# A change to a kernel

A Trainium2 kernel in raw Bass. Each change is traced through the code before it is run; then its result is given, and at the end why.

## The inputs

From the reference program:

~~~python
kernel_name = 'mk_prb_d2_jaxref_r4_9a1ab1'
~~~

The reference program's inputs, by name, type and shape:

~~~text
L0_attn_x: float32 [4, 1024, 256]
L0_attn_Wq: float32 [256, 256]
L0_attn_Wk: float32 [256, 256]
L0_attn_Wv: float32 [256, 256]
L0_ffn_Wr: float32 [256, 8]
L0_ffn_br: float32 [8]
L0_ffn_W1: float32 [8, 256, 1024]
L0_ffn_b1: float32 [8, 1024]
L0_ffn_W2: float32 [8, 1024, 256]
L0_ffn_b2: float32 [8, 256]
L1_attn_W_qkv: float32 [256, 768]
L1_attn_W_out: float32 [256, 256]
L1_ffn_W_r: float32 [256, 256]
L1_ffn_W_k: float32 [256, 256]
L1_ffn_W_v: float32 [256, 256]
L1_ffn_mu_r: float32 [256]
L1_ffn_mu_k: float32 [256]
~~~

## The kernel

This version passes the check below. Parts that the changes do not touch are left out, as marked.

~~~python
from contextlib import ExitStack
import concourse.bass as bass
from concourse import mybir
F32 = mybir.dt.float32
F32R = mybir.dt.float32r
BF16 = mybir.dt.bfloat16
I32 = mybir.dt.int32
U32 = mybir.dt.uint32
ALU = mybir.AluOpType
ACT = mybir.ActivationFunctionType
X = mybir.AxisListType.X
ds = bass.ds
# ... lines 13 to 15 left out
def hold(eng, semaphore, value, passed):
    eng.wait_ge(semaphore, value)
    eng.sem_inc(passed, 1)
class Shapes:
    def __init__(self, x, W1):
        self.B, self.T, self.D = x.shape
        self.E, _, self.H = W1.shape
        self.N = self.B * self.T
        self.DC = self.D // P
        self.HC = self.H // P
        self.BT = self.T // P
# ... lines 27 to 30 left out
        assert self.DC == 2 and self.B == 4 and self.MT % 2 == 1
# ... lines 32 to 51 left out
def norm_route_attend(nc, s, x, Wq, Wk, Wv, Wr, br, b1, W1, W2, xn_rows, dispatched):
    B, BT, NT, D, DC, E, K, T, M, MT = s.B, s.BT, s.NT, s.D, s.DC, s.E, s.K, s.T, s.M, s.MT
    ps = s.ps
    with ExitStack() as ctx:
        def sb(name, shape, dt=F32):
            return ctx.enter_context(nc.sbuf_tensor(name, shape, dt))
        def sem(name):
            return ctx.enter_context(nc.semaphore(name))
        xnT = sb("xnT", [P, DC, s.N])
        xn = s.raw[:, :].rearrange("p (u i d) -> p u i d", u=2, i=BT)
        xh, xl = sb("xh", [P, DC, T], F32R), sb("xl", [P, DC, T], F32R)
        qkh, qkl = sb("qkh", [P, 2, DC, T], F32R), sb("qkl", [P, 2, DC, T], F32R)
        vh, vl = sb("vh", [P, BT, D], F32R), sb("vl", [P, BT, D], F32R)
        wh, wl = sb("wh", [P, 3, DC, D], F32R), sb("wl", [P, 3, DC, D], F32R)
        prob = sb("prob", [P, 2, T])
# ... lines 67 to 73 left out
        lgT = sb("lgT", [E, 2, T])
# ... lines 75 to 86 left out
        x_loaded = [sem(f"x_loaded{b}") for b in range(B)]
        w_loaded, small_loaded = sem("w_loaded"), sem("small_loaded")
        const_ready, zero_ready, zero_filled = sem("const_ready"), sem("zero_ready"), sem("zero_filled")
        wh_ready, wl_ready = sem("wh_ready"), sem("wl_ready")
        b1_turned, b1_ready = sem("b1_turned"), sem("b1_ready")
        stats_done, mv_done, std_done, rstd_done, xn_ready = (sem(n) for n in (
            "stats_done", "mv_done", "std_done", "rstd_done", "xn_ready"))
        xn_stored = [sem(f"xn_stored{u}") for u in range(2)]
        turned, xnT_ready, lgT_mm, lgT_ready, lg_turned, lg_ready = (sem(n) for n in (
            "turned", "xnT_ready", "lgT_mm", "lgT_ready", "lg_turned", "lg_ready"))
        step, passed = sem("step"), sem("passed")
        centered, exp_done, picked, counted, routed = (sem(n) for n in (
            "centered", "exp_done", "picked", "counted", "routed"))
        row_loaded = [sem(f"row_loaded{u}") for u in range(4)]
        slot_staged = sem("slot_staged")
        scattered = [sem(f"scattered{u}") for u in range(4)]
        xh_ready, xl_ready, proj_mm, proj_hi, proj_lo = (sem(n) for n in (
            "xh_ready", "xl_ready", "proj_mm", "proj_hi", "proj_lo"))
        score_mm, max_done, prob_ready, prob_turned, pT_hi, pT_lo, pv_mm, inv_done, attended = (sem(n) for n in (
# ... lines 106 to 108 left out
        def sequences(eng, body):
            body(0, True, False)
            with eng.Fori(1, B - 1) as b:
                body(b, False, False)
            body(B - 1, False, True)
        ORDER = (7, 6, 5, 4, 3, 2, 1, 0)
        NPROJ = 2 * DC * (T // 512) + BT // 2
        block = ctx.enter_context(nc.Block())
        @block.sync
        def _(sp):
            xv = x.rearrange("b (i p) d -> b p i d", p=P)
            for b in range(B):
                sp.dma_start(s.x_acc[:, b * BT * D:(b + 1) * BT * D].rearrange("p (i d) -> p i d", d=D),
                             xv[b]).then_inc(x_loaded[b], 16)
                if b == 0:
# ... lines 124 to 126 left out
                    for n, w in enumerate((Wq, Wk, Wv)):
                        sp.dma_start(w3[:, n], w.rearrange("(c p) e -> p c e", p=P)).then_inc(w_loaded, 16)
            for b in range(B):
                sp.wait_ge(xn_ready, b + 1)
                sp.dma_start(xn_rows.rearrange("(b i p) d -> b p i d", b=B, p=P)[b], xn[:, b % 2]
# ... lines 132 to 136 left out
            for u in range(2):
                sp.wait_ge(xn_stored[u], 16 * (B // 2))
# ... lines 139 to 142 left out
            with sp.Fori(1, NT // 4) as g:
# ... lines 144 to 150 left out
        def _(pool):
            pool.memset(zero[:, :], 0.0).then_inc(zero_ready, 1)
            pool.memset(s.ident[:, :], 0.0).then_inc(const_ready, 1)
            pool.memset(ident_b[:, :], 0.0).then_inc(const_ready, 1)
            pool.memset(above[:, :], 0.0).then_inc(const_ready, 1)
            pool.memset(earlier[:, :], 1.0).then_inc(const_ready, 1)
            pool.memset(ones[:, :], 1.0).then_inc(const_ready, 1)
            pool.memset(s.eps[:, :], EPS).then_inc(const_ready, 1)
            pool.iota(tile_no[:, :], [[1, MT + 1]], base=0, channel_multiplier=0,
                      allow_small_or_imprecise_dtypes=True).then_inc(const_ready, 1)
            pool.iota(rank8[:, :], [[-1, E]], base=E, channel_multiplier=0,
                      allow_small_or_imprecise_dtypes=True).then_inc(const_ready, 1)
            pool.wait_ge(const_ready, 8)
            for m in (s.ident, ident_b):
                pool.affine_select(out=m[:, :], in_=m[:, :], compare_op=ALU.not_equal, fill=1.0, base=0,
                                   pattern=[[-1, P]], channel_multiplier=1).then_inc(const_ready, 1)
            pool.affine_select(out=above[:, :], in_=above[:, :], compare_op=ALU.is_ge, fill=MASKED, base=0,
                               pattern=[[-1, P]], channel_multiplier=1).then_inc(const_ready, 1)
            pool.affine_select(out=earlier[:, :], in_=earlier[:, :], compare_op=ALU.is_gt, fill=0.0, base=0,
                               pattern=[[1, P]], channel_multiplier=-1).then_inc(const_ready, 1)
            pool.wait_ge(routed, 1)
            pool.wait_ge(zero_filled, 16)
            def scatter(t, u, turn):
                if turn is not None:
                    hold(pool, scattered[u], 16 * K * turn, passed)
                pool.tensor_copy(slot_now[:, u, :], s.slots[:, ds(K * t, K)]).then_inc(slot_staged, 1)
                hold(pool, slot_staged, t + 1, passed)
                hold(pool, row_loaded[u], 16 if turn is None else 16 * turn + 16, passed)
# ... lines 179 to 183 left out
            with pool.Fori(1, NT // 4) as g:
# ... lines 185 to 189 left out
        def _(pe):
            pe.wait_ge(const_ready, 12)
            pe.wait_ge(small_loaded, 48)
            pe.transpose(ps[:, 7, 0:E * s.HC], b1r[:, :], s.ident[0:E * s.HC, 0:E * s.HC]).then_inc(b1_turned, 1)
            def turn_tokens(b):
                pe.wait_ge(xn_ready, b + 1)
                for q in range(4):
                    c, half = q // 2, q % 2
                    if b > 0:
                        pe.wait_ge(xnT_ready, 4 * b - 3 + q)
# ... lines 200 to 202 left out
                    mm.then_inc(turned, 1)
            def route(b):
                pe.wait_ge(xnT_ready, 4 * b + 4)
                if b > 0:
                    pe.wait_ge(lgT_ready, b)
                for half in range(2):
                    for c in range(DC):
                        at = b * T + half * 512
                        mm = pe.matmul(ps[0:E, 4 + half, :], wr[:, c, :], xnT[:, c, at:at + 512],
# ... lines 212 to 221 left out
            for n in range(B + 2):
                if n < B:
                    turn_tokens(n)
                if 0 < n <= B:
# ... lines 226 to 257 left out
            def attend(b, first, last):
# ... lines 259 to 273 left out
                def turn(a):
                    pe.wait_ge(prob_ready, BT * b + a + 1)
                    if a > 0:
                        pe.wait_ge(pT_lo, BT * b + a)
                    for j in range(ORDER[a] + 1):
                        mm = pe.transpose(ps[:, 4 + j // 4, (j % 4) * P:(j % 4 + 1) * P],
                                          prob[:, a % 2, j * P:(j + 1) * P], s.ident[:, :])
                    mm.then_inc(prob_turned, 1)
# ... lines 282 to 290 left out
                for a in range(BT):
                    if a + 1 < BT:
                        scores(a + 1)
                    turn(a)
                    if 0 < a < BT - 1:
                        values(a - 1)
                if not last:
# ... lines 298 to 301 left out
                if not last:
# ... lines 303 to 305 left out
        def _(act):
            act.wait_ge(b1_turned, 1)
            act.activation(s.b1T[:, :], ps[:, 7, 0:E * s.HC], ACT.Copy).then_inc(b1_ready, 1)
            act.wait_ge(const_ready, 12)
# ... lines 310 to 317 left out
            for n in range(B + 2):
                if n + 1 < B:
                    deviation(n + 1)
                if n < B:
                    for q in range(4):
                        act.wait_ge(turned, 4 * n + q + 1)
                        at = n * T + q % 2 * 512
                        act.activation(xnT[:, q // 2, at:at + 512], ps[:, q, :], ACT.Copy).then_inc(xnT_ready, 1)
                if 0 < n <= B:
# ... lines 327 to 335 left out
                if n == 2:
                    act.activation(xh[:, :, :], xnT[:, :, 0:T], ACT.Copy).then_inc(xh_ready, 1)
# ... lines 338 to 350 left out
            def attend(b, first, last):
# ... lines 352 to 365 left out
                for a in range(BT):
                    if a + 1 < BT:
                        softmax(a + 1)
                    if a == 4 and not last:
                        act.activation(xh[:, :, :], xnT[:, :, ds((b + 1) * T, T)], ACT.Copy).then_inc(xh_ready, 1)
                    turned_hi(a)
                if not last:
# ... lines 373 to 375 left out
        def _(dve):
            V = nc.vector
            dve.sem_inc(attended, 2)
            dve.wait_ge(const_ready, 12)
# ... lines 380 to 388 left out
            def normalize(b):
# ... lines 390 to 393 left out
                if b >= 2:
                    dve.wait_ge(turned, 4 * (b - 1))
                    dve.wait_ge(xn_stored[b % 2], 16)
                for i in range(BT):
                    t = b * BT + i
                    op = V.tensor_scalar(xn[:, b % 2, i, :], x_tile(t), mv[:, t, 0:1], rstd[:, t:t + 1],
                                         ALU.subtract, ALU.mult)
# ... lines 401 to 403 left out
            V.tensor_tensor(wl[:, :, :, :], w3[:, :, :, :], wh[:, :, :, :].bitcast(F32), ALU.subtract
                            ).then_inc(wl_ready, 1)
            for b in range(B):
                normalize(b)
                if b + 1 < B:
                    statistics(b + 1)
            dve.wait_ge(xh_ready, 1)
            V.tensor_tensor(xl[:, :, :], xnT[:, :, 0:T], xh[:, :, :].bitcast(F32), ALU.subtract).then_inc(xl_ready, 1)
# ... lines 412 to 420 left out
            def project_lo(b, results):
                for n in results:
                    dve.wait_ge(proj_hi, NPROJ * b + n + 1)
                    if n < 8:
                        at = (slice(None), n // 4, n // 2 % 2, slice(n % 2 * 512, (n % 2 + 1) * 512))
                        V.scalar_tensor_tensor(qkl[at], ps[:, n % 4, :], D ** -0.5 if n < 4 else 1.0,
                                               qkh[at].bitcast(F32), ALU.mult, ALU.subtract).then_inc(proj_lo, 1)
                    else:
                        at = (slice(None), slice(2 * (n - 8), 2 * (n - 8) + 2), slice(None))
                        V.tensor_tensor(vl[at], ps[:, n % 4, :].rearrange("p (j d) -> p j d", j=2),
                                        vh[at].bitcast(F32), ALU.subtract).then_inc(proj_lo, 1)
            lg = logits[:, :].rearrange("p (t e) -> p t e", e=E)
            dve.wait_ge(lg_ready, B)
            dve.wait_ge(turned, 4 * B)
            for u in range(2):
                dve.wait_ge(xn_stored[u], 16 * (B // 2))
            then(V.tensor_reduce(col[:, 0, :], lg, X, ALU.max))
            V.tensor_tensor(R[0], lg, per_tile(col[:, 0, :]), ALU.subtract).then_inc(centered, 1)
            dve.wait_ge(exp_done, 1)
            then(V.tensor_reduce(col[:, 1, :], R[1], X, ALU.add))
            then(V.reciprocal(col[:, 2, :], col[:, 1, :]))
            then(V.tensor_tensor(R[2], R[1], per_tile(col[:, 2, :]), ALU.mult))
            def pick(p, best, one_hot, scratch, key):
                then(V.tensor_reduce(best, p, X, ALU.max))
                then(V.tensor_tensor(scratch, p, per_tile(best), ALU.is_equal))
                then(V.tensor_tensor(scratch, scratch, per_expert(rank8[:, :]), ALU.mult))
# ... lines 447 to 451 left out
            then(V.scalar_tensor_tensor(R[1], R[3], -4.0, R[2], ALU.mult, ALU.add))
            pick(R[1], col[:, 5, :], R[4], R[0], col[:, 4, :])
            V.tensor_tensor(R[6], R[3], R[4], ALU.add).then_inc(picked, 1)
            project_lo(0, range(5, 8))
            then(V.tensor_tensor(col[:, 6, :], col[:, 3, :], col[:, 5, :], ALU.add))
            then(V.reciprocal(col[:, 7, :], col[:, 6, :]))
            gv = s.gates[:, :].rearrange("p (t k) -> p t k", k=K)
            then(V.tensor_tensor(gv[:, :, 0], col[:, 3, :], col[:, 7, :], ALU.mult))
            then(V.tensor_tensor(gv[:, :, 1], col[:, 5, :], col[:, 7, :], ALU.mult))
# ... lines 461 to 465 left out
            def rank():
                total = R[8]
                for e in range(E):
                    op = V.tensor_tensor_scan(R[5][:, :, e], col[:, 0, :], total[:, :, e], 0.0, ALU.mult, ALU.add)
                then(op)
                then(V.tensor_tensor(R[7], R[5], total, ALU.subtract))
            def place_experts():
                then(V.tensor_scalar(expert_int[:, :], R[5][:, NT - 1, :], float(M - 1), None, ALU.add))
# ... lines 474 to 476 left out
                then(V.tensor_tensor_scan(expert_row[:, 2, :], expert_row[:, 1, :], expert_row[:, 0, :], 0.0,
                                          ALU.mult, ALU.add))
                then(V.tensor_tensor(expert_row[:, 3, :], expert_row[:, 2, :], expert_row[:, 0, :], ALU.subtract))
                then(V.tensor_scalar(expert_row[:, 4, :], expert_row[:, 3, :], float(M), None, ALU.mult))
            def place_tokens():
                then(V.tensor_tensor(R[7], R[7], per_expert(expert_row[:, 4, :]), ALU.add))
                then(V.tensor_tensor(R[7], R[7], R[9], ALU.add))
                sv = s.slots[:, :].rearrange("p (t k) -> p t k", k=K)
                for k in range(K):
                    then(V.tensor_tensor(R[0], R[7], R[3 + k], ALU.mult))
                    then(V.tensor_reduce(col[:, 1, :], R[0], X, ALU.add))
                    then(V.tensor_copy(sv[:, :, k], col[:, 1, :]))
            def tiles_of_experts():
                then(V.tensor_tensor(cmp[:, :, :], tile_no[:, :].unsqueeze(2).to_broadcast([P, MT + 1, E - 1]),
                                     expert_row[:, 2, 0:E - 1].unsqueeze(1).to_broadcast([P, MT + 1, E - 1]), ALU.is_ge))
                then(V.tensor_reduce(cnt[:, :], cmp[:, :, :], X, ALU.add))
                V.tensor_copy(s.tile_expert[:, :], cnt[:, :]).then_inc(routed, 1)
            def attend(b, first, last):
# ... lines 495 to 500 left out
                def turned_lo(a):
                    dve.wait_ge(pT_hi, BT * b + a + 1)
                    n = ORDER[a] + 1
                    V.tensor_tensor(pTl[:, a % 2, 0:n, :].rearrange("p j q -> p (j q)"),
                                    ps[:, 4:6, :].rearrange("p h k -> p (h k)")[:, 0:n * P],
                                    pTh[:, a % 2, 0:n, :].rearrange("p j q -> p (j q)").bitcast(F32),
                                    ALU.subtract).then_inc(pT_lo, 1)
                def add_attention(a):
# ... lines 509 to 512 left out
                    V.scalar_tensor_tensor(x_tile(b * BT + i), ps[:, 6 + a % 2, 0:D], row_inv[:, i:i + 1],
                                           x_tile(b * BT + i), ALU.mult, ALU.add).then_inc(attended, 1)
                row_max(0)
                for a in range(BT):
                    if a + 1 < BT:
                        row_max(a + 1)
                    if first and a < 4:
                        (rank, place_experts, place_tokens, tiles_of_experts)[a]()
                    if a == 5 and not last:
                        dve.wait_ge(xh_ready, b + 2)
                        V.tensor_tensor(xl[:, :, :], xnT[:, :, ds((b + 1) * T, T)], xh[:, :, :].bitcast(F32),
                                        ALU.subtract).then_inc(xl_ready, 1)
                    turned_lo(a)
                    if 0 < a < BT - 1:
                        add_attention(a - 1)
                if not last:
# ... lines 529 to 531 left out
                if not last:
                    project_lo(b + 1, range(8, NPROJ))
            sequences(dve, attend)
def experts(nc, s, W1, W2, b2, dispatched, expert_out):
    D, DC, E, H, HC, M, MT = s.D, s.DC, s.E, s.H, s.HC, s.M, s.MT
# ... lines 537 to 539 left out
    with ExitStack() as ctx:
        def sb(name, shape, dt=F32):
            return ctx.enter_context(nc.sbuf_tensor(name, shape, dt))
        def sem(name):
            return ctx.enter_context(nc.semaphore(name))
# ... lines 545 to 555 left out
        b2_loaded, passed = sem("b2_loaded"), sem("passed")
        rows_loaded = [sem(f"rows_loaded{u}") for u in range(2)]
        w1_loaded = [s.raw_loaded[0], sem("w1_loaded_odd")]
        w2_loaded = [s.raw_loaded[1], sem("w2_loaded_odd")]
        y_stored = [sem(f"y_stored{u}") for u in range(2)]
        w1_hi, w1_lo, w2_hi, w2_lo = sem("w1_hi"), sem("w1_lo"), sem("w2_hi"), sem("w2_lo")
        rows_turned, xT_hi, xT_lo = sem("rows_turned"), sem("xT_hi"), sem("xT_lo")
        up_mm, relu_done, h_hi, h_lo, down_mm, y_done = (sem(n) for n in (
            "up_mm", "relu_done", "h_hi", "h_lo", "down_mm", "y_done"))
        def tiles(eng, body):
            body(0, 0)
            body(0, 1)
            with eng.Fori(1, MT // 2) as g:
                body(g, 0)
                body(g, 1)
            body(MT // 2, 0)
# ... lines 572 to 575 left out
        def first(g):
            return isinstance(g, int) and g == 0
        def expert_of(eng, g, u):
            return eng.value_load(s.tile_expert[0:1, ds(2 * g + u, 1)], min_val=0, max_val=E - 1)
        block = ctx.enter_context(nc.Block())
        @block.sync
        def _(sp):
            def load(g, u):
                j = 2 * g + u
                e = expert_of(sp, g, u)
                if not first(g):
# ... lines 587 to 589 left out
                if not first(g):
# ... lines 591 to 597 left out
            tiles(sp, load)
        @block.gpsimd
        def _(pool):
# ... lines 601 to 610 left out
            def body(g, u):
                if not is_last(g, u):
                    ng, nu = following(g, u)
                    hold(pool, w2_loaded[nu], 16 * ng + 16, passed)
                    if not (isinstance(g, int) and 2 * g + u == 0):
                        hold(pool, down_mm, 2 * g + u, passed)
                    for q in range(NQ):
                        split(ng, nu, q)
                store(g, u)
            tiles(pool, body)
# ... lines 621 to 623 left out
        def _(pe):
# ... lines 625 to 636 left out
            def body(g, u):
                j = 2 * g + u
                pe.wait_ge(xT_lo, j + 1)
                for q in range(NQ):
                    pe.wait_ge(w1_lo, NQ * j + q + 1)
                    for k in (2 * q, 2 * q + 1):
                        for c in range(DC):
                            ws = slice(k * P, (k + 1) * P)
                            mm = three(ps[:, q, (k % 2) * M:(k % 2 + 1) * M], w1h[:, u, c, ws], w1l[:, u, c, ws],
                                       xTh[:, c, :], xTl[:, c, :], c == 0, c == DC - 1)
                    mm.then_inc(up_mm, 1)
                if not is_last(g, u):
                    turn_rows(*following(g, u))
                if not (isinstance(g, int) and j == 0):
                    pe.wait_ge(y_done, j)
                for k in range(HC):
                    if k % 2 == 0:
                        pe.wait_ge(h_lo, NQ * j + k // 2 + 1)
                        pe.wait_ge(w2_lo, NQ * j + k // 2 + 1)
                    for part in range(MS):
                        bank = 5 if part else 4
                        rs = slice(part * P, (part + 1) * P)
                        mm = three(ps[:, bank, 0:D], hh[:, k, rs], hl[:, k, rs], w2h[:, u, k, :], w2l[:, u, k, :],
                                   k == 0, k == HC - 1)
                mm.then_inc(down_mm, 1)
            tiles(pe, body)
        @block.scalar
        def _(act):
# ... lines 665 to 675 left out
            def body(g, u):
                j = 2 * g + u
                e = expert_of(act, g, u)
                ng, nu = following(g, u)
                for q in range(NQ):
                    act.wait_ge(up_mm, NQ * j + q + 1)
                    for k in (2 * q, 2 * q + 1):
                        op = act.activation(h32[:, k, :], ps[:, q, (k % 2) * M:(k % 2 + 1) * M], ACT.Relu,
                                            bias=s.b1T[:, ds(e * HC + k, 1)])
                    op.then_inc(relu_done, 1)
                    act.wait_ge(relu_done, NQ * j + q + 1)
                    act.activation(hh[:, 2 * q:2 * q + 2, :], h32[:, 2 * q:2 * q + 2, :], ACT.Copy).then_inc(h_hi, 1)
                    if not is_last(g, u) and q > 0:
                        if q == 1:
                            act.wait_ge(w1_loaded[nu], 16 * ng + 16)
                        if q == NQ - 1:
                            turned_hi(ng, nu)
                        split(ng, nu, q - 1)
                if not is_last(g, u):
                    split(ng, nu, NQ - 1)
            tiles(act, body)
        @block.vector
        def _(dve):
            V = nc.vector
            def split1(g, u, q):
                dve.wait_ge(w1_hi, NQ * (2 * g + u) + q + 1)
                cols = slice(q * H // NQ, (q + 1) * H // NQ)
                V.tensor_tensor(w1l[:, u, :, cols], w1raw[u][:, :, cols], w1h[:, u, :, cols].bitcast(F32),
                                ALU.subtract).then_inc(w1_lo, 1)
            def split2(g, u, q):
                dve.wait_ge(w2_hi, NQ * (2 * g + u) + q + 1)
                ks = slice(2 * q, 2 * q + 2)
                V.tensor_tensor(w2l[:, u, ks], w2raw[u][:, ks], w2h[:, u, ks].bitcast(F32), ALU.subtract
                                ).then_inc(w2_lo, 1)
            def turned_lo(g, u):
                dve.wait_ge(xT_hi, 2 * g + u + 1)
                V.tensor_tensor(xTl[:, :, :], ps[:, 6, :].rearrange("p (c m) -> p c m", c=DC),
                                xTh[:, :, :].bitcast(F32), ALU.subtract).then_inc(xT_lo, 1)
            for q in range(NQ):
                split1(0, 0, q)
            turned_lo(0, 0)
# ... lines 717 to 719 left out
            def body(g, u):
                j = 2 * g + u
                e = expert_of(dve, g, u)
                ng, nu = following(g, u)
                for q in range(NQ):
                    dve.wait_ge(h_hi, NQ * j + q + 1)
                    at = (slice(None), slice(2 * q, 2 * q + 2), slice(None))
                    V.tensor_tensor(hl[at], h32[at], hh[at].bitcast(F32), ALU.subtract).then_inc(h_lo, 1)
                    if not is_last(g, u) and q > 0:
                        if q == NQ - 1:
                            turned_lo(ng, nu)
                        split1(ng, nu, q - 1)
                        if q > 1:
                            split2(ng, nu, q - 2)
                if not is_last(g, u):
                    split2(ng, nu, NQ - 2)
                    split1(ng, nu, NQ - 1)
                    split2(ng, nu, NQ - 1)
                dve.wait_ge(down_mm, j + 1)
                if not first(g):
                    dve.wait_ge(y_stored[u], 16 * g)
                for part in range(MS):
                    op = V.tensor_tensor(y[:, u, part, :], ps[:, 4 + part, 0:D], b2all[:, ds(e * D, D)], ALU.add)
                op.then_inc(y_done, 1)
            tiles(dve, body)
def combine_and_layer1(nc, s, expert_out, W_qkv, W_out, W_r, W_k, W_v, mu_r, mu_k, rope_cos, rope_sin, out):
    B, BT, D, DC, T, K = s.B, s.BT, s.D, s.DC, s.T, s.K
    HD = rope_cos.shape[1]
    HP = P // HD
    NG = BT // 2
    LOADS = 2 + 3 + 2 * DC + 2
    HB = T // 2
    ps = s.ps
    with ExitStack() as ctx:
        def sb(name, shape, dt=F32):
            return ctx.enter_context(nc.sbuf_tensor(name, shape, dt))
        def sem(name):
            return ctx.enter_context(nc.semaphore(name))
# ... lines 758 to 763 left out
        xnT = sb("xnT1", [P, DC, T + 1])
        step_T = sb("step_T", [P, DC, T])
        xrT, xkT = sb("xrT", [P, DC, T]), sb("xkT", [P, DC, T])
# ... lines 767 to 769 left out
        oT = sb("oT", [P, DC, T])
        qT, act_k = xkT, step_T
# ... lines 772 to 780 left out
        xh, xl = sb("xh1", [P, DC, T], F32R), sb("xl1", [P, DC, T], F32R)
        wT = sb("wT", [P, 3, DC, D])
        mu = sb("mu", [P, 2, DC])
        cos, sin = sb("cos", [P, BT, HD]), sb("sin", [P, BT, HD])
        den = sb("den", [P, 2, 2, DC, HP])
        loaded, const_ready, weights_turned, weights_ready, passed = (sem(n) for n in (
            "loaded", "const_ready1", "weights_turned", "weights_ready", "passed1"))
        slot_staged, first_added, combined = sem("slot_staged1"), sem("first_added"), sem("combined")
# ... lines 789 to 795 stand in the diff
        qT_mm, qT_ready, kv_mm, kv_ready, v_mm, gated = (sem(n) for n in (
            "qT_mm", "qT_ready", "kv_mm", "kv_ready", "v_mm", "gated"))
        nd_mm, den_clipped, den_inv, att_ready, att_turned, oT_ready = (sem(n) for n in (
            "nd_mm", "den_clipped", "den_inv", "att_ready", "att_turned", "oT_ready"))
        wh_ready, wl_ready, xh_ready, xl_ready = (sem(n) for n in ("wh_ready1", "wl_ready1", "xh_ready1", "xl_ready1"))
        out_mm, out_added, final, stored = (sem(n) for n in ("out_mm", "out_added", "final", "stored"))
        def x_tile(t, n=1):
            return s.x_acc[:, ds(t * D, n * D)]
# ... lines 804 to 812 stand in the diff
            def feature_rows(w):
                return w.rearrange("(c p) e -> p c e", p=P)
            sp.dma_start(wqkv[:, :, :], feature_rows(W_qkv)).then_inc(loaded, 16)
            sp.dma_start(wout[:, :, :], feature_rows(W_out)).then_inc(loaded, 16)
            for n, w in enumerate((W_r, W_k, W_v)):
                sp.dma_start(wraw[:, n], feature_rows(w)).then_inc(loaded, 16)
            for n, m in enumerate((mu_r, mu_k)):
                for c in range(DC):
                    sp.dma_start(mu[:, n, c:c + 1], m[c * P:(c + 1) * P].rearrange("(p a) -> p a", a=1)
# ... lines 822 to 824 left out
            with sp.Fori(0, B) as b:
                sp.wait_ge(final, NG * b + NG)
                sp.dma_start(out.rearrange("b (i p) d -> b p i d", p=P)[b],
                             x_tile(b * BT, BT).rearrange("p (i d) -> p i d", d=D)).then_inc(stored, 16)
# ... lines 829 to 836 stand in the diff
                    pool.tensor_copy(slot_now[:, i, :], s.slots[:, K * t:K * t + K]).then_inc(slot_staged, 1)
                    pool.wait_ge(slot_staged, t + 1)
                    for k in range(K):
# ... lines 840 to 846 stand in the diff
            heads = same_head[:, :].rearrange("p (h f) -> p h f", f=HD)
            pool.wait_ge(const_ready, 3)
            pool.affine_select(out=heads, in_=heads, compare_op=ALU.is_ge, fill=0.0, base=0,
                               pattern=[[-HD, HP], [0, HD]], channel_multiplier=1).then_inc(const_ready, 1)
            pool.wait_ge(const_ready, 4)
            pool.affine_select(out=heads, in_=heads, compare_op=ALU.is_gt, fill=0.0, base=HD,
# ... lines 853 to 863 stand in the diff
                    for half in range(2):
                        to = slice(half * HD // 2, (half + 1) * HD // 2)
                        fro = slice((1 - half) * HD // 2, (2 - half) * HD // 2)
                        table = sin[:, 2 * n:2 * n + 2, to].unsqueeze(2).to_broadcast([P, 2, 2 * D // HD, HD // 2])
                        op = pool.tensor_tensor(dst[:, :, :, to], src[:, :, :, fro], table, ALU.mult)
                    op.then_inc(rotated, 1)
            def finish(b):
                for n in range(NG):
                    pool.wait_ge(out_added, NG * b + n + 1 + NG)
                    pool.tensor_tensor(x_tile(b * BT + 2 * n, 2), x_tile(b * BT + 2 * n, 2),
                                       gate[:, 2 * n:2 * n + 2, :].rearrange("p j d -> p (j d)"), ALU.add
                                       ).then_inc(final, 1)
            pool.wait_ge(loaded, 16 * LOADS)
            for b in range(B):
                rotate(b)
                for ahead in ((1, 2) if b == 0 else (b + 2,)):
                    if ahead < B:
                        gather(ahead)
                finish(b)
        @block.tensor
        def _(pe):
# ... lines 885 to 892 left out
            def turn(b, half):
                for c in range(DC):
                    q = 2 * half + c
                    if c == 0:
                        hold(pe, xn_ready, 2 * b + half + 1, passed)
                    for i in range(4):
                        mm = pe.transpose(ps[:, q, i * P:(i + 1) * P], xn[:, half * 4 + i, c * P:(c + 1) * P],
                                          s.ident[:, :])
                    mm.then_inc(turned, 1)
            def product(dst, lhsT, rhs):
                pe.matmul(dst, lhsT(0), rhs(0), start=True, stop=False)
                return pe.matmul(dst, lhsT(1), rhs(1), start=False, stop=True)
            def product_of_parts(dst, ah, al, bh, bl):
                for c in range(DC):
                    pe.matmul(dst, ah(c), bh(c), start=(c == 0), stop=False)
                    pe.matmul(dst, ah(c), bl(c), start=False, stop=False)
                    mm = pe.matmul(dst, al(c), bh(c), start=False, stop=(c == DC - 1))
                return mm
            def tile_of(i):
# ... lines 912 to 922 stand in the diff
                        i = 2 * n + j
                        ah, al = (lambda c: xh[:, c, tile_of(i)]), (lambda c: xl[:, c, tile_of(i)])
                        product_of_parts(ps[:, (4 + 3 * n + j) % 8, :], ah, al,
                                         lambda c: wqkvh[:, c, 0:2 * D], lambda c: wqkvl[:, c, 0:2 * D])
# ... lines 927 to 938 stand in the diff
                        mm = product(ps[:, 4 + n, j * D:(j + 1) * D], lambda c: xrT[:, c, tile_of(2 * n + j)],
                                     lambda c: wT[:, 0, c, :])
                    mm.then_inc(r_mm, 1)
# ... lines 942 to 973 left out
                for h in range(2):
# ... lines 975 to 981 left out
                    if h and not last:
                        turn(b + 1, 0)
# ... lines 984 to 986 left out
                            mm = product(ps[:, 4 + n, j * D:(j + 1) * D], lambda c: oT[:, c, tile_of(2 * n + j)],
                                         lambda c: wout[:, c, :])
                        mm.then_inc(out_mm, 1)
# ... lines 990 to 996 stand in the diff
            act.wait_ge(loaded, 16 * LOADS)
            act.activation(wqkvh[:, :, :], wqkv[:, :, :], ACT.Copy).then_inc(wh_ready, 1)
# ... lines 999 to 1005 stand in the diff
                    act.wait_ge(mv_done, 2 * b + h + 1)
                    at = slice(4 * h, 4 * h + 4)
                    act.activation(std[:, at], mv[:, at, 1], ACT.Sqrt, bias=s.eps[:, 0:1]).then_inc(std_done, 1)
                    act.wait_ge(shift_done, 2 * b + h + 1)
                    for i in range(4 * h, 4 * h + 4):
                        op = act.activation(xn[:, i, :], x_tile(b * BT + i), ACT.Identity, bias=shift[:, i:i + 1],
                                            scale=rstd[:, i:i + 1])
                    op.then_inc(xn_ready, 1)
            def turned_out(b, halves):
                for q in range(2 * halves[0], 2 * halves[-1] + 2):
                    act.wait_ge(turned, 4 * b + q + 1)
                    h, c = q // 2, q % 2
                    act.activation(xnT[:, c, 1 + h * HB:1 + (h + 1) * HB], ps[:, q, :], ACT.Copy
                                   ).then_inc(xnT_ready, 1)
# ... lines 1020 to 1029 stand in the diff
                for n in range(NG):
                    act.wait_ge(qkv_mm, NG * b + n + 1)
                    act.wait_ge(feat_done, NG * b + n + 1)
                    for j in range(2):
                        bank = ps[:, (4 + 3 * n + j) % 8, :]
                        act.activation(qk[:, n % 2, j, 0:D], bank[:, 0:D], ACT.Copy, scale=HD ** -0.5)
                        act.activation(qk[:, n % 2, j, D:2 * D], bank[:, D:2 * D], ACT.Copy)
# ... lines 1037 to 1042 stand in the diff
                for n in range(4):
                    act.wait_ge(k_mm, 4 * b + n + 1)
                    m, h = n // 2, n % 2
                    act.activation(act_k[:, m, h * HB:(h + 1) * HB], ps[:, n, :], ACT.Relu).then_inc(k_out, 1)
                act.wait_ge(rotated, NG * b + NG)
                for n in range(NG):
                    act.wait_ge(r_mm, NG * b + n + 1)
                    act.activation(gate[:, 2 * n:2 * n + 2, :], pair_of_tiles(ps[:, 4 + n, :]), ACT.Sigmoid
                                   ).then_inc(gate_ready, 1)
                for n in range(4):
                    act.wait_ge(qT_mm, 4 * b + n + 1)
                    c, h = n // 2, n % 2
                    act.activation(qT[:, c, h * HB:(h + 1) * HB], ps[:, n, :], ACT.Copy).then_inc(qT_ready, 1)
                if not last:
                    normed(b + 1, [0, 1])
                for m in range(4):
                    h, c = m // 2, m % 2
# ... lines 1060 to 1066 stand in the diff
        def _(dve):
            V = nc.vector
            dve.sem_inc(feat_done, 2)
            dve.sem_inc(out_added, NG)
            def turned_lo(b, halves):
                for q in range(2 * halves[0], 2 * halves[-1] + 2):
                    dve.wait_ge(xh_ready, 4 * b + q + 1)
                    h, c = q // 2, q % 2
                    V.tensor_tensor(xl[:, c, h * HB:(h + 1) * HB], xnT[:, c, 1 + h * HB:1 + (h + 1) * HB],
                                    xh[:, c, h * HB:(h + 1) * HB].bitcast(F32), ALU.subtract).then_inc(xl_ready, 1)
            def combine(b, halves):
                for h in halves:
                    half = range(4 * h, 4 * h + 4)
                    for k in range(K):
                        for i in half:
                            t = b * BT + i
                            if k == 0:
                                dve.wait_ge(gathered[i], 16 * K * (b + 1))
                            op = V.scalar_tensor_tensor(x_tile(t), picked_rows[:, i, k, :],
                                                        s.gates[:, ds(K * t + k, 1)], x_tile(t), ALU.mult, ALU.add)
                        if k == 0:
                            op.then_inc(first_added, 1)
                            dve.wait_ge(first_added, 2 * b + h + 1)
                    op.then_inc(combined, 1)
                    hold(dve, combined, 2 * b + h + 1, passed)
                    for i in half:
                        op = V.bn_stats(stats[:, i, :], x_tile(b * BT + i))
                    op.then_inc(stats_done, 1)
                    hold(dve, stats_done, 2 * b + h + 1, passed)
                    for i in half:
                        op = V.bn_aggr(mv[:, i, :], stats[:, i, :])
                    op.then_inc(mv_done, 1)
                    at = slice(4 * h, 4 * h + 4)
                    dve.wait_ge(std_done, 2 * b + h + 1)
                    V.reciprocal(rstd[:, at], std[:, at]).then_inc(rstd_done, 1)
                    dve.wait_ge(rstd_done, 2 * b + h + 1)
                    V.scalar_tensor_tensor(shift[:, at], mv[:, at, 0], -1.0, rstd[:, at], ALU.mult, ALU.mult
                                           ).then_inc(shift_done, 1)
            combine(0, [0])
            dve.wait_ge(wh_ready, 1)
            V.tensor_tensor(wqkvl[:, :, :], wqkv[:, :, :], wqkvh[:, :, :].bitcast(F32), ALU.subtract
# ... lines 1108 to 1123 stand in the diff
                                    qk[:, n % 2].rearrange("p j (h f) -> p j h f", f=HD),
                                    cos[:, 2 * n:2 * n + 2, :].unsqueeze(2).to_broadcast([P, 2, 2 * D // HD, HD]),
                                    ALU.mult).then_inc(straight_done, 1)
                    dve.wait_ge(straight_done, NG * b + n + 1)
                    dve.wait_ge(rotated, NG * b + n + 1)
# ... lines 1129 to 1134 stand in the diff
                for n in range(4):
                    dve.wait_ge(k_out, 4 * b + n + 1)
                    m, h = n // 2, n % 2
# ... lines 1138 to 1149 stand in the diff
                    V.tensor_tensor(at, pair_of_tiles(ps[:, (6 + n) % 8, :]), at, ALU.mult).then_inc(gated, 1)
                for n in range(NG):
                    dve.wait_ge(nd_mm, NG * b + n + 1)
                    two = slice((2 + 2 * n) % 8, (2 + 2 * n) % 8 + 2)
# ... lines 1154 to 1157 left out
                    dve.wait_ge(den_inv, NG * b + n + 1)
                    for j in range(2):
                        op = V.tensor_tensor(att[:, 2 * n + j, :].rearrange("p (c h f) -> p c h f", c=DC, f=HD),
                                             nd[:, j, :, 0:P].rearrange("p c (h f) -> p c h f", f=HD),
# ... lines 1162 to 1172 stand in the diff
def build(nc, t, out):
    s = Shapes(t["L0_attn_x"], t["L0_ffn_W1"])
    xn_rows = nc.dram_tensor("xn_rows", [s.N, s.D], F32, kind="Internal").ap()
    dispatched = nc.dram_tensor("dispatched", [s.MT * s.M, s.D], F32, kind="Internal").ap()
# ... lines 1177 to 1191 left out
def _rope_tables(T, D):
# ... lines 1193 to 1195 left out
    freqs = (_np.arange(T, dtype=_np.float32)[:, None] * inv.astype(_np.float32)[None, :]).astype(_np.float32)
# ... lines 1197 to 1199 left out
def kernel(**inputs):
# ... lines 1201 to 1204 left out
    _, T, D = inputs["L0_attn_x"].shape
    cos, sin = _rope_tables(T, D)
# ... lines 1207 to 1215 left out
~~~

## The check

Each version is built for the chip and then run in the instruction-level simulator with its race detector on. The run must end, and the outputs must be finite and agree with the reference within bounds. A version can fail by a data race, a semaphore race, a deadlock, NaN or inf, wrong values, a read of memory that it has not written, or a refusal by the build. The simulator fills memory that was never written with NaN and refuses most reads of bytes that still belong to an earlier tile.

## Change 1, to the kernel above

~~~diff
--- before.py
+++ after.py
@@ -789,7 +789,8 @@
         gathered = [sem(f"gathered{u}") for u in range(BT)]
         stats_done, mv_done, std_done, rstd_done, shift_done, xn_ready = (sem(n) for n in (
             "stats_done1", "mv_done1", "std_done1", "rstd_done1", "shift_done1", "xn_ready1"))
-        turned, xnT_ready, step_ready, mixed = sem("turned1"), sem("xnT_ready1"), sem("step_ready"), sem("mixed")
+        turned, xnT_ready, step_ready = sem("turned1"), sem("xnT_ready1"), sem("step_ready")
+        k_mixed, r_mixed = sem("k_mixed"), sem("r_mixed")
         qkv_mm, qkv_out, rotated, straight_done, summed, clipped, exp_done, feat_done = (sem(n) for n in (
             "qkv_mm", "qkv_out", "rotated", "straight_done", "summed", "clipped", "exp_done1", "feat_done"))
         k_mm, k_out, squared, r_mm, gate_ready = (sem(n) for n in ("k_mm", "k_out", "squared", "r_mm", "gate_ready"))
@@ -804,9 +805,12 @@
         def pair_of_tiles(bank):
             return bank.rearrange("p (j d) -> p j d", j=2)
         def sequences(eng, body):
-            with eng.Fori(0, B - 1) as b:
-                body(b, False)
-            body(B - 1, True)
+            body(0, True, False)
+            with eng.Fori(1, B - 1) as b:
+                body(b, False, False)
+            body(B - 1, False, True)
+        def step_at(first):
+            return 2 if first else 0
         block = ctx.enter_context(nc.Block())
         @block.sync
         def _(sp):
@@ -829,8 +833,8 @@
             sp.wait_ge(stored, 16 * B)
         @block.gpsimd
         def _(pool):
-            def gather(b):
-                for i in range(BT):
+            def gather(b, tiles=range(BT)):
+                for i in tiles:
                     t = b * BT + i
                     if b > 0 and i % 4 == 0:
                         pool.wait_ge(combined, 2 * (b - 1) + i // 4 + 1)
@@ -840,7 +844,7 @@
                         pool.indirect_dma_start(out=picked_rows[:, i, k, :], out_offset=None, in_=expert_out,
                                                 in_offset=bass.IndirectOffsetOnAxis(ap=slot_now[:, i, k:k + 1], axis=0)
                                                 ).then_inc(gathered[i], 16)
-            gather(0)
+            gather(0, range(BT // 2))
             pool.memset(same_head[:, :], 1.0).then_inc(const_ready, 1)
             pool.memset(xnT[:, :, 0:1], 0.0).then_inc(const_ready, 1)
             pool.memset(v1[:, :, :, P:P + 1], 1.0).then_inc(const_ready, 1)
@@ -853,11 +857,13 @@
                                pattern=[[HD, HP], [0, HD]], channel_multiplier=-1).then_inc(const_ready, 1)
             pool.wait_ge(const_ready, 5)
             pool.tensor_copy(head_of[:, :], heads[:, :, 0]).then_inc(const_ready, 1)
+            gather(0, range(BT // 2, BT))
             def rotate(b):
-                pool.wait_ge(xnT_ready, 4 * b + 4)
-                pool.tensor_tensor(step_T[:, :, :], xnT[:, :, 1:T + 1], xnT[:, :, 0:T], ALU.subtract
-                                   ).then_inc(step_ready, 1)
                 for n in range(NG):
+                    if n == step_at(b == 0):
+                        pool.wait_ge(xnT_ready, 4 * b + 4)
+                        pool.tensor_tensor(step_T[:, :, :], xnT[:, :, 1:T + 1], xnT[:, :, 0:T], ALU.subtract
+                                           ).then_inc(step_ready, 1)
                     pool.wait_ge(qkv_out, NG * b + n + 1)
                     src = qk[:, n % 2].rearrange("p j (h f) -> p j h f", f=HD)
                     dst = rot[:, n % 2].rearrange("p j (h f) -> p j h f", f=HD)
@@ -912,11 +918,13 @@
                 return slice(i * P, (i + 1) * P)
             def half_of(h):
                 return slice(h * HB, (h + 1) * HB)
-            def body(b, last):
-                pe.wait_ge(out_added, NG * b + NG)
+            def body(b, first, last):
+                pe.wait_ge(out_added, NG * b + NG - 1)
                 for n in range(NG):
                     if n % 2 == 0:
                         pe.wait_ge(xl_ready, 4 * b + 2 + n)
+                    if n == 1:
+                        pe.wait_ge(out_added, NG * b + NG)
                     if n >= 2:
                         pe.wait_ge(qkv_out, NG * b + n - 1)
                     for j in range(2):
@@ -927,12 +935,15 @@
                         mm = product_of_parts(ps[:, (6 + 3 * n) % 8, j * D:(j + 1) * D], ah, al,
                                               lambda c: wqkvh[:, c, 2 * D:3 * D], lambda c: wqkvl[:, c, 2 * D:3 * D])
                     mm.then_inc(qkv_mm, 1)
-                pe.wait_ge(mixed, b + 1)
+                    if first and n == 1:
+                        turn(0, 1)
+                pe.wait_ge(k_mixed, b + 1)
                 pe.wait_ge(qkv_out, NG * b + 3)
                 for n in range(4):
                     m, h = n // 2, n % 2
                     product(ps[:, n, :], lambda c: wT[:, 1, c, tile_of(m)], lambda c: xkT[:, c, half_of(h)]
                             ).then_inc(k_mm, 1)
+                pe.wait_ge(r_mixed, b + 1)
                 pe.wait_ge(qkv_out, NG * b + 4)
                 for n in range(NG):
                     for j in range(2):
@@ -990,7 +1001,6 @@
                 if not last:
                     turn(b + 1, 1)
             turn(0, 0)
-            turn(0, 1)
             sequences(pe, body)
         @block.scalar
         def _(act):
@@ -999,7 +1009,6 @@
             act.wait_ge(weights_turned, 1)
             act.activation(wT[:, :, :, :].rearrange("p n c d -> p n (c d)"), ps[:, 4:7, :], ACT.Copy
                            ).then_inc(weights_ready, 1)
-            act.wait_ge(const_ready, 6)
             act.activation(unused[:, :], s.eps[:, 0:1], ACT.Sqrt)
             def normed(b, halves):
                 for h in halves:
@@ -1020,10 +1029,11 @@
                     act.wait_ge(xnT_ready, 4 * b + q + 1)
                     act.activation(xh[:, c, h * HB:(h + 1) * HB], xnT[:, c, 1 + h * HB:1 + (h + 1) * HB], ACT.Copy
                                    ).then_inc(xh_ready, 1)
-            for h in range(2):
-                normed(0, [h])
-                turned_out(0, [h])
-            def body(b, last):
+            act.wait_ge(const_ready, 3)
+            normed(0, [0])
+            turned_out(0, [0])
+            normed(0, [1])
+            def body(b, first, last):
                 def features(n):
                     act.wait_ge(clipped, NG * b + n + 1)
                     act.activation(qk[:, n % 2], qk[:, n % 2], ACT.Exp).then_inc(exp_done, 1)
@@ -1037,6 +1047,8 @@
                     act.activation(v1[:, 2 * n:2 * n + 2, :, 0:P],
                                    ps[:, (6 + 3 * n) % 8, :].rearrange("p (j c f) -> p j c f", j=2, c=DC), ACT.Copy
                                    ).then_inc(qkv_out, 1)
+                    if first and n == 1:
+                        turned_out(0, [1])
                     if n > 0:
                         features(n - 1)
                 features(NG - 1)
@@ -1060,7 +1072,7 @@
                     act.wait_ge(att_turned, 4 * b + m + 1)
                     act.activation(oT[:, c, h * HB:(h + 1) * HB], ps[:, 2 + c, :], ACT.Copy).then_inc(oT_ready, 1)
                 if not last:
-                    act.wait_ge(mixed, b + 1)
+                    act.wait_ge(r_mixed, b + 1)
                     turned_out(b + 1, [0, 1])
             sequences(act, body)
         @block.vector
@@ -1108,16 +1120,18 @@
                             ).then_inc(wl_ready, 1)
             turned_lo(0, [0])
             combine(0, [1])
-            turned_lo(0, [1])
-            def body(b, last):
+            def body(b, first, last):
+                def mix(dst, m, done):
+                    for c in range(DC):
+                        op = V.scalar_tensor_tensor(dst[:, c, :], step_T[:, c, :], mu[:, m, c:c + 1], xnT[:, c, 0:T],
+                                                    ALU.mult, ALU.add)
+                    op.then_inc(done, 1)
                 for n in range(NG):
-                    if n == 1:
+                    if first and n == 2:
+                        turned_lo(0, [1])
+                    if n == step_at(first):
                         dve.wait_ge(step_ready, b + 1)
-                        for m, dst in enumerate((xrT, xkT)):
-                            for c in range(DC):
-                                op = V.scalar_tensor_tensor(dst[:, c, :], step_T[:, c, :], mu[:, m, c:c + 1], xnT[:, c, 0:T],
-                                                            ALU.mult, ALU.add)
-                        op.then_inc(mixed, 1)
+                        mix(xkT, 1, k_mixed)
                     dve.wait_ge(qkv_out, NG * b + n + 1)
                     a = straight[:, n % 2]
                     V.tensor_tensor(a.rearrange("p j (h f) -> p j h f", f=HD),
@@ -1129,6 +1143,8 @@
                     V.tensor_tensor(a, a, rot[:, n % 2], ALU.add).then_inc(summed, 1)
                     dve.wait_ge(summed, NG * b + n + 1)
                     V.tensor_scalar(qk[:, n % 2], a, 0.0, None, ALU.min).then_inc(clipped, 1)
+                    if n == step_at(first):
+                        mix(xrT, 0, r_mixed)
                     dve.wait_ge(exp_done, NG * b + n + 1)
                     V.scalar_tensor_tensor(feat[:, 2 * n:2 * n + 2, :], a, 0.0, qk[:, n % 2], ALU.max, ALU.add
                                            ).then_inc(feat_done, 1)
@@ -1138,12 +1154,14 @@
                     at = act_k[:, m, h * HB:(h + 1) * HB]
                     V.tensor_tensor(at, at, at, ALU.mult).then_inc(squared, 1)
                 if not last:
-                    combine(b + 1, [0, 1])
+                    combine(b + 1, [0])
                 dve.wait_ge(kv_mm, b + 1)
                 for c in range(DC):
                     V.tensor_tensor(kv[:, c, 0:P], ps[:, 4 + c, 0:P], same_head[:, :], ALU.mult)
                     op = V.tensor_scalar(kv[:, c, P:P + HP], head_of[:, :], ps[:, 4 + c, P:P + 1], None, ALU.mult)
                 op.then_inc(kv_ready, 1)
+                if not last:
+                    combine(b + 1, [1])
                 for n in range(NG):
                     dve.wait_ge(v_mm, NG * b + n + 1)
                     at = gate[:, 2 * n:2 * n + 2, :]
@@ -1162,11 +1180,13 @@
                                              den[:, n % 2, j].unsqueeze(3).to_broadcast([P, DC, HP, HD]), ALU.mult)
                     op.then_inc(att_ready, 1)
                 for n in range(NG):
+                    if n == NG - 1 and not last:
+                        turned_lo(b + 1, [0])
                     dve.wait_ge(out_mm, NG * b + n + 1)
                     V.tensor_tensor(x_tile(b * BT + 2 * n, 2), x_tile(b * BT + 2 * n, 2), ps[:, 4 + n, :], ALU.add
                                     ).then_inc(out_added, 1)
                 if not last:
-                    turned_lo(b + 1, [0, 1])
+                    turned_lo(b + 1, [1])
             dve.wait_ge(loaded, 16 * LOADS)
             dve.wait_ge(const_ready, 6)
             sequences(dve, body)
~~~

### Trace

1. The diff hunk by hunk, in order.
   - Semaphores: `mixed` splits into `k_mixed` and `r_mixed`.
   - `sequences`: body 0 becomes its own call with `first=True`; the Fori starts at 1. `step_at` gives 2 for the first sequence and 0 otherwise.
   - Pool `gather`: takes a tile range; `gather(0)` is split around the constants. This touches `slot_now`, `picked_rows` and `gathered`.
   - Pool `rotate`: the `step_T` subtraction moves inside the n loop.
   - PE body: first wait on `out_added` is lowered by one, the full wait moves to n=1; `turn(0, 1)` (banks 2, 3) moves after n=1 of the first body; waits use `k_mixed` and `r_mixed`.
   - ACT prologue: `const_ready` 6 becomes 3; `turned_out(0, [1])` moves into body 0 after n=1.
   - ACT tail: waits `r_mixed`.
   - DVE: `turned_lo(0, [1])` moves into body 0 at n=2; mixes split; `combine(b+1)` splits around `kv`; `turned_lo(b+1)` splits around the last `out_added`.

2. Sizes. `turn` uses `half * 4 + i`, and a half fills a 512-wide bank, so T=1024, BT=8, NG=4, HB=512. `feat_done` starts at 2 and `out_added` at 4.

3. Are the names and the mix writes sound? `k_mixed` is raised after both chunks of `mix(xkT, 1, ...)`, and PE waits on it before reading `xkT`; `r_mixed` guards `xrT` in the same way. Both are raised once per sequence, which matches `b + 1`. Index 1 is mu_k and index 0 is mu_r, as in the removed `enumerate((xrT, xkT))`. The values agree.

4. Does the lower `out_added` wait expose a bank? For b=1, PE needs 4+3=7: the initial 4 plus three of body 0. Those three evacuated banks 4, 5 and 6. n=0 writes banks `(4+0+j)%8` = 4, 5 and `6`. Bank 7 is first written at n=1 (`(4+3)%8`), after `out_added` reaches 8. The banks match the counts.

5. Constants and gather. ACT's `const_ready` 3 means all three memsets have finished, since the fourth increment lies behind pool's own `pool.wait_ge(const_ready, 3)`. ACT writes `xnT[:, c, 1:]` and `v1[..., 0:P]`, neither needing increments 4 to 6. DVE keeps `dve.wait_ge(const_ready, 6)`. The split gather stages tiles in the same order, so `slot_staged` reaches t+1 as before.

6. Banks around the moved `turn(0, 1)`. It writes banks 2 and 3 after n=1, whose matmuls used 7, 0 and 1. At n=2 PE writes `(10+j)%8` = 2, 3, and first waits `xl_ready` for `4*0+2+2` = 4. That count implies ACT has read banks 2 and 3. No overlap arises, provided that count can be reached.

7. Who raises `xl_ready` to 4 in sequence 0? Before `sequences`, DVE runs `turned_lo(0, [0])`, which covers q=0 and 1 and raises it to 2. The deleted `turned_lo(0, [1])` used to raise it to 4 before the body. Now DVE raises 3 and 4 only under `if first and n == 2`, so after its own trips n=0 and n=1.

8. DVE trip n=0. It waits `qkv_out` 1 (ACT n=0), computes, waits `rotated` 1, raises `summed` 1 and `clipped` 1, then waits `exp_done` 1. Pool's trip 0 meets no step subtraction, since `step_at` is 2, so `rotated` 1 comes after `qkv_out` 1. For `exp_done` 1, ACT must run `features(0)`, which comes in its trip n=1. ACT's n=1 waits `qkv_mm` 2 and `feat_done` 2 (initial value 2). PE's n=1 needs `out_added` 4, already there, so `qkv_mm` reaches 2. Then ACT runs `turned_out(0, [1])`, waiting `turned` 3 and 4. PE issues `turn(0, 1)` straight after n=1, and `xn_ready` 2 comes from `normed(0, [1])`, which ACT did before its body; DVE did `combine(0, [1])` before its own. So `xh_ready` reaches 4, `features(0)` runs, `exp_done` becomes 1, and DVE raises `feat_done` to 3.

9. DVE trip n=1. `qkv_out` is 2, pool raises `rotated` 2, and DVE raises `clipped` 2. Its last wait is `dve.wait_ge(exp_done, NG * b + n + 1)`, which is 2. Which ACT instruction makes it 2? `features(1)`. ACT calls `features(n - 1)` at the end of trip n=2, so `features(1)` stands behind `act.wait_ge(qkv_mm, NG * b + n + 1)` = 3.

10. Can `qkv_mm` reach 3? Its third increment is at the end of PE's n=2, and that trip opens with `pe.wait_ge(xl_ready, 4 * b + 2 + n)` = 4. By step 7 increments 3 and 4 are in DVE's trip n=2, behind the `exp_done` wait of step 9.
    - DVE n=1 waits for ACT `features(1)`.
    - ACT n=2 waits for PE's `qkv_mm` 3.
    - PE n=2 waits for DVE's `xl_ready` 4.

11. Could another increment break the ring? `exp_done` is raised only in `features`, one per call; the initial `sem_inc` calls cover `feat_done` and `out_added` only. `xl_ready` is raised only in `turned_lo`, and the other calls lie in the tail of a body. `qkv_mm` gets one increment per PE trip. All the waits are on each engine's own in-order stream: the Trainium skill's architecture page gives each engine its own instruction stream and program counter, synchronised only by semaphores, so DVE cannot pass its wait to reach the later `turned_lo`. The removed prologue call had put `xl_ready` 4 ahead of this chain.

12. Pool does not help: at n=2 it waits `xnT_ready` 4, which is met, does the subtraction, then waits `qkv_out` 3, which ACT's trip n=2 would give. It stalls too.

13. The remaining places, briefly. The `combine(b+1, [1])` move puts `std_done` and `mv_done` of half 1 behind `kv_mm`. ACT's `normed(b+1, [0, 1])` is after its qT copies. Whether PE's `kv_mm` needs anything later from ACT lies in omitted lines. `turned_lo(b+1, [0])` before the last `out_added` needs `xh_ready` from `turn(b+1, 0)`, issued under `if h and not last`. `turned_out` handles q one at a time, so half 0 does not wait for `turn(b+1, 1)`; that part does not close a cycle.

14. Weighing. The mixes, bank counts and constant waits hold on the printed lines. The ring of step 10 involves no timing: in sequence 0, DVE, ACT and PE each wait on an increment placed behind another's wait. It is met in the first body on every schedule, before any output of this stage is stored. The forecast is a hang.

Verdict before the run: it deadlocks (chance of passing: 3 in 100).

### Result

The version deadlocked.

~~~text
DeadlockException: Deadlock detected!
simulate(): machine quiescent with 16 timeline(s) still parked — deadlock:
  core 0 I-4269: parked on SemWait { wait: SyncWait { sync_type: semaphore, id: 207, ant_name: Some("qkv_out"), wait_mode: sem_ge_imm, wait_value: Some(3), wait_reg: None }, receive_overhead_ns: 35 }
  core 0 I-4634: parked on SemWait { wait: SyncWait { sync_type: semaphore, id: 234, ant_name: Some("xl_ready1"), wait_mode: sem_ge_imm, wait_value: Some(4), wait_reg: None }, receive_overhead_ns: 12 }
  core 0 I-5427: parked on SemWait { wait: SyncWait { sync_type: semaphore, id: 206, ant_name: Some("qkv_mm"), wait_mode: sem_ge_imm, wait_value: Some(3), wait_reg: None }, receive_overhead_ns: 4 }
  core 0 I-5865: parked on SemWait { wait: SyncWait { sync_type: semaphore, id: 212, ant_name: Some("exp_done1"), wait_mode: sem_ge_imm, wait_value: Some(2), wait_reg: None }, receive_overhead_ns: 7 }
[cut]
~~~

## Trying a fix

Steps 9 and 10 found this ring: DVE is parked on `exp_done1` 2, ACT on `qkv_mm` 3, PE on `xl_ready1` 4, and Pool on `qkv_out` 3 as step 12 says. `turned_lo(0, [1])` must precede DVE's trip-1 `exp_done` wait; ACT's trip 1 already supplies its `xh_ready`.

~~~diff
--- before.py
+++ after.py
@@ -1128,5 +1128,5 @@
                     op.then_inc(done, 1)
                 for n in range(NG):
-                    if first and n == 2:
+                    if first and n == 1:
                         turned_lo(0, [1])
                     if n == step_at(first):
~~~

DVE enters trip 1 after `exp_done` 1, which ACT raises behind `turned_out(0, [1])`, so `xh_ready` is already 4 and `xl_ready` reaches 4 without trip 2. PE can then give `qkv_mm` 3. The write to `xl` covers half 1, while PE's first two trips read half 0. The risk is a hidden second fault: `step_T` shares `act_k`, but `clipped` 4 orders ACT's overwrite after the `xrT` mix. Left-out waits around `kv_mm` remain; a pass is likely. Chance of passing: 86 in 100.

The patched version passed the check.

The run confirms that the ring is gone and no second fault shows in the simulator; the patched version was not run on a chip. The patch cures the fault and keeps the moved `turned_lo(0, [1])` inside the first body, giving up only its place one trip later. The code shows another place: in trip n=1, between the `clipped` increment and the `exp_done` wait. The `step_T` ordering was not tested alone.

## Why change 1 failed

The deciding rule is in the code's waits, with the Trainium skill's statement that each engine has its own instruction stream and synchronises only through semaphores: a wait cannot be met by an increment that lies, through other engines, behind that same wait. Before the change, `turned_lo(0, [1])` stood ahead of the body and so ahead of every `exp_done` wait. A chip would hang too (not run).

The trace in hindsight. The forecast of a hang was right and by the real cause, which steps 7 to 10 traced; step 12 foresaw Pool's stall as well.

Step 11 has a false phrase: "the other calls lie in the tail of a body". Besides the two tail calls, `turned_lo(0, [0])` stands before the body; it raises `xl_ready` to 2, as step 7 says, so the ring stands.

Step 13 left the `kv_mm` question to omitted lines. The patched version keeps the split `combine` and passes, so that order does not deadlock in the simulator.

To carry over. When a producer call moves later in its engine's stream, as from a prologue into a loop, list the waits that now precede it on its own engine, and check that none needs an increment which comes, directly or through other engines, only after that producer's own increment.
